# A change to a kernel

A Trainium2 kernel in raw Bass. Each change is traced through the code before it is run; then its result is given, and at the end why.

## The inputs

From the reference program:

~~~python
kernel_name = 'mk_xattn_ffn_d2_seqx_r4_43a457'
~~~

The reference program's inputs, by name, type and shape:

~~~text
x: float32 [16, 256, 256]
ctx_1024: float32 [16, 256, 256]
L0_xattn_igate_w: float32 [8, 768]
L0_xattn_igate_b: float32 [8]
L0_xattn_fgate_w: float32 [8, 768]
L0_xattn_fgate_b: float32 [8]
L0_xattn_ln_scale: float32 [256]
L0_ffn_gate_w: float32 [16, 256]
L0_ffn_Wg: float32 [16, 512, 256]
L0_ffn_Wu: float32 [16, 512, 256]
L0_ffn_Wd: float32 [16, 256, 512]
L0_ffn_Ws_g: float32 [512, 256]
L0_ffn_Ws_u: float32 [512, 256]
L0_ffn_Ws_d: float32 [256, 512]
L1_ffn_Wg: float32 [256, 8]
L1_ffn_bg: float32 [8]
L1_ffn_W1: float32 [8, 256, 1024]
L1_ffn_b1: float32 [8, 1024]
L1_ffn_W2: float32 [8, 1024, 256]
L1_ffn_b2: float32 [8, 256]
L1_ffn_gamma: float32 [256]
L1_ffn_beta: float32 [256]
~~~

## The kernel

This version passes the check below. Parts that the changes do not touch are left out, as marked.

~~~python
import numpy as np
import concourse.bass as bass
from concourse import mybir
from contextlib import ExitStack
FP = mybir.dt.float32
BF = mybir.dt.bfloat16
U32 = mybir.dt.uint32
I32 = mybir.dt.int32
FR = mybir.dt.float32r
ALU = mybir.AluOpType
ACT = mybir.ActivationFunctionType
AX = mybir.AxisListType
B, S, D, NH = 16, 256, 256, 8
N = B * S
E0, F0, CAP = 16, 512, 32
E1, H1 = 8, 1024
NT = N // 128
TS = 256
TILES = (2 * N + E1 * (TS - 1)) // TS
EPS = 1e-5
REG = N + TS
R32 = float(np.sqrt(32.0))
SLP = (E1 * REG + TS) // 128
class Sig:
    def __init__(self, sem):
        self.sem, self.n, self.end, self.at = sem, 0, 0, {}
    def up(self, *key, by=1):
        self.n += by
        self.at[key] = self.n
        return self.sem, by
    def of(self, *key):
        if not self.end:
            return self.sem, 1
        return self.sem, self.at[key]
    def all(self):
        return self.sem, self.end or 1
class Bank:
    def __init__(self, t):
        self.t, self.until = t, None
    def take(self, sig, *key):
        was, self.until = self.until, (sig, key)
        return was[0].of(*was[1]) if was else None
class Turns:
    def __init__(self, banks):
        self.banks, self.i, self.got = banks, -1, {}
    def take(self, use, sig, *key):
# ... lines 47 to 49 left out
        return bank.t, bank.take(sig, *key)
    def of(self, *use):
        return self.got.get(use, self.banks[0].t)
# ... lines 53 to 58 left out
        return 0
def build(nc, A, out):
    ctx = ExitStack()
    with ctx:
        sigs = []
        def sig(name):
            s = Sig(ctx.enter_context(nc.semaphore(name)))
            sigs.append(s)
            return s
        def ring(name, n):
            return [sig(f"{name}{i}") for i in range(n)]
        def dram(name, shape, dt=FP):
            return nc.dram_tensor(name, shape, dt, kind="Internal").ap()
        dM = dram("dM", [B, NH, S])
        dH = dram("dH", [N, D])
        dACC = dram("dACC", [N, D])
        dX3 = dram("dX3", [N, D])
        dZ = dram("dZ", [N + TS, D])
        dSL = dram("dSL", [E1 * REG + TS, 2])
        dOUT = dram("dOUT", [N + TS, D])
        quad = ctx.enter_context(nc.psum_tensor("quad", [128, 4, 512], FP))
        banks = [Bank(quad[:, i, :]) for i in range(4)]
        banks += [Bank(ctx.enter_context(nc.psum_tensor(f"pb{i}", [128, 512], FP))) for i in range(4, 8)]
        turns = []
        def in_turn(bs):
            turns.append(Turns(bs))
            return turns[-1]
        class Mem:
            def __init__(self):
                self.st = ExitStack()
            def sb(self, name, shape, dt=FP):
                return self.st.enter_context(nc.sbuf_tensor(name, shape, dt))
            def ring(self, name, n, shape, dt=FP):
                return [self.sb(f"{name}{i}", shape, dt) for i in range(n)]
        def rows(b):
            return slice(256 * b, 256 * b + 256)
        def by_chunk(t):
            return t.rearrange("(c p) d -> p c d", p=128)
        def to_all(a, n):
            return a.rearrange("(a n) -> a n", a=1).to_broadcast([128, n])
        G = Mem()
# ... lines 100 to 107 left out
        mhalf = G.sb("mhalf", [128, 1])
        const_g = sig("const_pool")
        stage_done = sig("stage_done")
# ... lines 111 to 157 left out
        small_ld, ws_ld, rw_ld = sig("small_loaded"), sig("shared_w_loaded"), sig("router_w_loaded")
# ... lines 159 to 162 left out
        nM_st = sig("max_stored")
# ... lines 164 to 166 left out
        pe_prep, pe_att = sig("pe_prep"), sig("pe_attend")
        pe_tail, pe_ffn = sig("pe_tail"), sig("pe_shared")
        v_w, a_w = sig("dve_weights"), sig("act_weights")
        v_prep, v_att, v_tail = sig("dve_prep"), sig("dve_attend"), sig("dve_tail")
        v_ffn, v_rt = sig("dve_shared"), sig("dve_route")
        a_prep, a_att, a_tail = sig("act_prep"), sig("act_attend"), sig("act_tail")
        a_ffn, a_rt = sig("act_shared"), sig("act_route")
        g_prep, g_att, g_tail, g_ffn = sig("pool_prep"), sig("pool_attend"), sig("pool_tail"), sig("pool_shared")
        misc = in_turn(banks[6:8])
        STEPS1 = range(-7, 20)
        def seq(b):
            return b if 0 <= b < B else None
        def to_norm(s):
            if s == -3:
                return 4, 5
            return (s + 8,) if s != -4 and 0 <= s + 8 < B else ()
        def pair_of(p):
            return p if 0 <= p < B // 2 else None
        def heads(b):
            return slice(32 * (b % 4), 32 * (b % 4) + 8)
        def pe_stage1(pe):
# ... lines 188 to 198 left out
            def gates(g):
                bank, was = misc.take(("gate", g), v_prep, "rows", g)
# ... lines 201 to 282 left out
            def up(p, f, m):
                if p or f:
                    pe.wait_ge(*(a_ffn.of("gelu", *prev(p, f)) if m == 0 else v_ffn.of("gf", *prev(p, f))))
                if f == 0 and m == 0:
                    pe.wait_ge(*v_tail.of(2 * p + 1, "Hl"))
                    if p == 0:
                        pe.wait_ge(*v_w.of("ws", 2))
                n = 0
                for w, x in ((wsh, Hh), (wsh, Hl), (wsl, Hh)):
                    for k in range(2):
                        ins = pe.matmul(banks[4 + m].t[:, :], w[:, m, 512 * k + 128 * f:512 * k + 128 * f + 128],
                                        x[p % 2][:, k, :], start=n == 0, stop=n == 5)
                        n += 1
                ins.then_inc(*pe_ffn.up("up", p, f, m))
# ... lines 297 to 398 left out
        def dve_stage1(v):
            v.memset(epsc[:, :], R32 * 1e-6).then_inc(*v_w.up("eps"))
            def norm_x(b):
                s = qsm[b % 2]
                v.wait_ge(*xp_ld[b % 4].of(b))
                for c in range(2):
                    ins = v.bn_stats(s[:, c, 0:6], xp[b % 4][:, c, :])
# ... lines 406 to 412 left out
            def norm_q(b):
                s = qsm[b % 2]
                v.wait_ge(*g_prep.of("r", b))
                for c in range(2):
                    ins = v.tensor_scalar(xp[b % 4][:, c, :], xp[b % 4][:, c, :], s[:, c, 6:7], s[:, c, 8:9], ALU.subtract, ALU.mult)
                ins.then_inc(*v_prep.up("q", b))
            def forget_1(g):
# ... lines 420 to 422 left out
                v.tensor_scalar(r_ig[:, :], bank[:, 0:256], gb[:, 0:1], None, ALU.add).then_inc(*v_prep.up("rows", g))
                v.wait_ge(*v_prep.of("z0", g))
                v.scalar_tensor_tensor(out=r_e[:, :], in0=r_z[:, :], scalar=-1.0, in1=r_z[:, :],
                                       op0=ALU.mult, op1=ALU.min).then_inc(*v_prep.up("e", g))
            def forget_2(g):
# ... lines 428 to 431 left out
                v.tensor_tensor_scan(r_cs[:, :], ones[:, 0:256], r_z[:, :], 0.0, ALU.mult, ALU.add).then_inc(*v_prep.up("cs", g))
# ... lines 433 to 437 left out
                v.tensor_scalar(r_nM[:, :], r_M[:, :], -1.0, None, ALU.mult).then_inc(*v_prep.up("nM", g))
                v.tensor_tensor(r_t[:, :], r_cs[:, :], r_M[:, :], ALU.add).then_inc(*v_prep.up("t", g))
            def weigh_scores(b, c):
# ... lines 441 to 443 left out
                for k in range(2):
                    s0 = 256 * c + 128 * k
                    d = Dm[b % 2][:, c, 4 * k:4 * k + 4, :]
                    v.tensor_tensor(d, quad[:, :, s0:s0 + 128], d, ALU.mult).then_inc(*v_att.up("C", b, c, k))
            def mask_state(b):
                v.wait_ge(*pe_att.of("KV", b))
                v.tensor_tensor(KV[b % 2][:, :, :, :], quad[:, 2, 0:264].rearrange("p (k h d) -> p k h d", k=2, h=4),
                                hm4[:, :].unsqueeze(1).unsqueeze(3).to_broadcast([128, 2, 4, 33]), ALU.mult).then_inc(*v_att.up("KV", b))
            def add_state(b):
                v.wait_ge(*pe_att.of("qKV", b))
                o = Oo[b % 2][:, 1, :, :]
                v.tensor_tensor(o, quad[:, 3, 0:264].rearrange("p (h d) -> p h d", h=8),
                                cols[b // 4 % 2][:, 5, heads(b)].unsqueeze(2).to_broadcast([128, 8, 33]), ALU.mult).then_inc(*v_att.up("O", b))
# ... lines 457 to 459 left out
            def tail_heads(b):
# ... lines 461 to 463 left out
                v.scalar_tensor_tensor(out=n_[:, 0, :, :], in0=o[:, :, :, 32], scalar=-1.0, in1=o[:, :, :, 32],
                                       op0=ALU.mult, op1=ALU.max).then_inc(*v_tail.up(b, "abs"))
# ... lines 466 to 471 left out
                v.tensor_tensor(h1[b % 2][:, :, :].rearrange("p c (h d) -> p (c h) d", h=8),
                                o[:, :, :, :].rearrange("p c h d -> p (c h) d")[:, :, 0:32],
                                n_[:, 0, :, :].rearrange("p c h -> p (c h)").unsqueeze(2).to_broadcast([128, 16, 32]),
                                ALU.mult).then_inc(*v_tail.up(b, "h"))
                v.wait_ge(*v_tail.of(b, "h"))
                for c in range(2):
                    ins = v.bn_stats(s[:, 0, c, 0:6], h1[b % 2][:, c, :])
# ... lines 479 to 486 left out
                for c in range(2):
                    ins = v.scalar_tensor_tensor(out=h1[b % 2][:, c, :], in0=h1[b % 2][:, c, :], scalar=s[:, 0, c, 6:7],
                                                 in1=lns[:, :], op0=ALU.subtract, op1=ALU.mult)
                ins.then_inc(*v_tail.up(b, "hw"))
            def tail_residual(b):
# ... lines 492 to 495 left out
                for c in range(2):
                    ins = v.scalar_tensor_tensor(out=x1[b % 6][:, c, :], in0=h1[b % 2][:, c, :], scalar=s[:, 0, c, 8:9],
                                                 in1=xr[b % 2][:, c, :], op0=ALU.mult, op1=ALU.add)
                ins.then_inc(*v_tail.up(b, "x1"))
                v.wait_ge(*v_tail.of(b, "x1"))
                for c in range(2):
                    ins = v.bn_stats(s[:, 1, c, 0:6], x1[b % 6][:, c, :])
# ... lines 503 to 507 left out
            def tail_norm(b):
# ... lines 509 to 513 left out
                for c in range(2):
                    ins = v.tensor_scalar(Ht[b % 2][:, c, :], x1[b % 6][:, c, :], s[:, 1, c, 6:7], s[:, 1, c, 8:9], ALU.subtract, ALU.mult)
# ... lines 516 to 521 left out
            def gate_up(p, f):
# ... lines 523 to 526 left out
                v.tensor_tensor(gf[:, :], gs[f % 2][:, :], banks[5].t[:, :], ALU.mult).then_inc(*v_ffn.up("gf", p, f))
# ... lines 528 to 533 left out
            def route_max(r):
# ... lines 535 to 538 left out
                v.tensor_tensor(l3, l3, sm1[:, :].unsqueeze(2).to_broadcast([128, 16, E0]), ALU.subtract).then_inc(*v_rt.up("sub", r))
            def route_prob(r):
# ... lines 541 to 546 left out
                v.tensor_tensor(l3, l3, sm1[:, :].unsqueeze(2).to_broadcast([128, 16, E0]), ALU.mult).then_inc(*v_rt.up("prob", r))
# ... lines 548 to 579 left out
            def gate_weights():
                v.wait_ge(*small_ld.all())
# ... lines 582 to 584 left out
            def other_weights():
                v.wait_ge(*rw_ld.all())
# ... lines 587 to 684 left out
        def act_stage1(a):
# ... lines 686 to 690 left out
            def forget_log(g):
# ... lines 692 to 694 left out
                a.activation(r_l[:, :], r_l[:, :], ACT.Ln, bias=ones[:, 0:1]).then_inc(*a_prep.up("ln", g))
            def forget_exp(g):
                a.wait_ge(*v_prep.of("t", g))
                a.activation(r_ee[:, :], r_t[:, :], ACT.Exp, scale=-1.0)
                a.activation(r_wf[:, 0:128], r_a[:, 0:128], ACT.Exp, bias=r_nM[:, 127:128])
                a.activation(r_wf[:, 128:256], r_nM[:, 128:256], ACT.Exp, bias=r_M[:, 127:128]).then_inc(*a_prep.up("wf", g))
            def cols_copy(g):
# ... lines 702 to 708 left out
                a.activation(cols[g % 2][:, 2:4, :], bank[:, 256:512].rearrange("p (i t) -> p i t", i=2), ACT.Identity,
                             scale=R32, bias=epsc[:, 0:1]).then_inc(*a_prep.up("cols", g, 0))
# ... lines 711 to 720 left out
            def decay(b, c):
# ... lines 722 to 729 left out
                for h in range(NH):
                    col = 32 * (b % 4) + h
                    ins = a.activation(Dm[b % 2][:, c, h, :], MB[b % 2][:, h, 128 * c:128 * c + 128], ACT.Exp,
                                       bias=cols[b // 4 % 2][:, c, col:col + 1])
# ... lines 734 to 769 left out
            for s in STEPS1:
# ... lines 771 to 774 left out
                if s % 2 == 0:
# ... lines 776 to 810 left out
                    if s == -4:
                        for m in range(3):
                            a.wait_ge(*ws_ld.all())
# ... lines 814 to 839 left out
        def pool_stage1(g):
# ... lines 841 to 844 left out
            g.memset(mhalf[:, :], -0.5).then_inc(*const_g.up("ones"))
# ... lines 846 to 861 left out
            def rsqrt(s, sig_, what, b):
                g.tensor_scalar(s[:, :, 9:10], s[:, :, 7:8], EPS, None, ALU.add).then_inc(*sig_.up(what + "+", b))
                g.wait_ge(*sig_.of(what + "+", b))
                g.tensor_tensor(s[:, :, 8:9], s[:, :, 9:10], mhalf[:, :].unsqueeze(1).to_broadcast([128, 2, 1]),
                                ALU.pow).then_inc(*sig_.up(what, b))
# ... lines 867 to 869 left out
            def weigh_v(b):
# ... lines 871 to 874 left out
                g.tensor_tensor(wV[b % 2][:, :, :], V[b % 2][:, 0, :, :],
                                cols[b // 4 % 2][:, 4, heads(b)].unsqueeze(2).to_broadcast([128, 8, 33]), ALU.mult).then_inc(*g_att.up("wV", b))
# ... lines 877 to 923 left out
        def sp_stage1(sp):
            def x_in(b):
                if b >= 4:
                    sp.wait_ge(*pe_prep.of("q", b - 4))
                sp.dma_start(xp[b % 4][:, :, :], by_chunk(A["x"][rows(b), :])).then_inc(*xp_ld[b % 4].up(b, by=16))
            def ctxT_in(b):
                if b >= 8:
                    sp.wait_ge(*pe_att.of("S", b - 8))
                sp.dma_start(cT[b % 8][:, :, :], A["ctxT"][:, rows(b)].rearrange("(k p) t -> p k t", p=128)
                             ).then_inc(*cT_ld[b % 8].up(b, by=16))
            def ctx_in(b):
                if b >= 2:
                    sp.wait_ge(*pe_att.of("KV", b - 2))
                sp.dma_start(cb[b % 2][:, :, :], by_chunk(A["ctx"][rows(b), :])).then_inc(*cb_ld[b % 2].up(b, by=16))
            def residual_in(b):
                if b >= 2:
                    sp.wait_ge(*v_tail.of(b - 2, "x1"))
                sp.dma_start(xr[b % 2][:, :, :], by_chunk(A["x"][rows(b), :])).then_inc(*xr_ld[b % 2].up(b, by=16))
            def max_out(g):
                sp.wait_ge(*v_prep.of("nM", g))
                for j in range(4):
                    sp.dma_start(dM[4 * g + j], r_nM[32 * j:32 * j + 8, :]).then_inc(*nM_st.up(g, by=16))
            def max_in(b):
# ... lines 947 to 950 left out
                sp.dma_start(MB[b % 2][:, :, :].rearrange("p h t -> p (h t)"),
                             to_all(dM[b].rearrange("h t -> (h t)"), NH * S)).then_inc(*MB_ld[b % 2].up(b, by=16))
            def h_out(b):
                sp.wait_ge(*v_tail.of(b, "Ht"))
                sp.dma_start(by_chunk(dH[rows(b), :]), Ht[b % 2][:, :, :]).then_inc(*H_st[b % 2].up(b, by=16))
            for b in range(4):
                x_in(b)
            for t, w in enumerate((A["igate_w"], A["fgate_w"])):
                sp.dma_start(gw0[:, t, :, :], w.rearrange("k p h -> p k h")).then_inc(*small_ld.up("w", t, by=16))
# ... lines 960 to 962 left out
            for t, w in enumerate((A["igate_b"], A["fgate_b"])):
                for j in range(4):
                    sp.dma_start(gb[32 * j:32 * j + 8, t:t + 1], w.rearrange("(n a) -> n a", a=1)).then_inc(*small_ld.up("b", t, j, by=16))
            sp.dma_start(lns[:, :], to_all(A["ln_scale"], D)).then_inc(*small_ld.up("ln", by=16))
            sp.dma_start(rw[:, :, :], A["gate_w"].rearrange("(k p) e -> p k e", p=128)).then_inc(*rw_ld.up("rw", by=16))
            def acc_out(p, tt):
                r0 = 512 * p + 128 * tt
                sp.wait_ge(*v_ffn.of("ys", p, tt))
                sp.dma_start(dACC[r0:r0 + 128, :], ys[tt][:, :]).then_inc(*acc_st[tt].up(p, by=16))
            for s in STEPS1:
                y, p = seq(s - 1), pair_of(s // 2 - 2)
                g = (s + 3) // 4 if s % 4 == 1 and 0 <= (s + 3) // 4 < 4 else None
                if s == -7:
                    for b in range(2, 5):
                        ctxT_in(b)
                    for m, (w, k) in enumerate((("Ws_g", 2), ("Ws_u", 2), ("Ws_d", 4))):
                        sp.dma_start(ws_raw(m).rearrange("p (k f) -> p k f", k=k),
                                     A[w].rearrange("(k p) f -> p k f", p=128)).then_inc(*ws_ld.up(m, by=16))
# ... lines 981 to 990 left out
                if 4 <= s + 10 < B:
# ... lines 992 to 1002 left out
            for s in (*acc_st, *H_st):
                sp.wait_ge(*s.all())
# ... lines 1005 to 1022 left out
        w1_ld = sig("w1_loaded")
        pe_ex, v_ex, a_ex = sig("pe_expert"), sig("dve_expert"), sig("act_expert")
# ... lines 1025 to 1036 left out
            def up(x, f, m):
                bank = banks[2 * m + f % 2]
                was = bank.take(*((a_ex, "gelu", x, f) if m == 0 else (v_ex, "gf", x, f)))
                if was:
                    pe.wait_ge(*was)
                if f == 0:
                    pe.wait_ge(*v_ex.of("w", x, m))
                if f == 0 and m == 0:
                    pe.wait_ge(*v_ex.of("xl", x, 3))
                n = 0
                for a_, b_ in ((ewh, xeh), (ewl, xeh), (ewh, xel)):
                    for k in range(2):
                        ins = pe.matmul(bank.t[:, :], a_[m][x % 2][:, 512 * k + 128 * f:512 * k + 128 * f + 128],
                                        b_[x % 2][:, k, :], start=n == 0, stop=n == 5)
                        n += 1
                ins.then_inc(*pe_ex.up("up", x, f, m))
# ... lines 1053 to 1078 left out
        def dve_stage2(v):
# ... lines 1080 to 1088 left out
            def gate_up(x, f):
                v.wait_ge(*a_ex.of("gelu", x, f))
                v.wait_ge(*pe_ex.of("up", x, f, 1))
                v.tensor_tensor(egf[f % 2][:, :], eg[f % 2][:, :], banks[2 + f % 2].t[:, :], ALU.mult).then_inc(*v_ex.up("gf", x, f))
# ... lines 1093 to 1111 left out
        def act_stage2(a):
# ... lines 1113 to 1134 left out
            def scaled(x, tt):
# ... lines 1136 to 1138 left out
                a.activation(ye[x % 2][:, tt, :], yb_ex.of(x, tt)[:, 0:256], ACT.Copy, scale=wJ[:, tt, x:x + 1]
# ... lines 1140 to 1159 left out
        def pool_stage2(g):
            def gather(x):
                if x >= 2:
                    g.wait_ge(*pe_ex.of("x", x - 2, 3))
                for bg in range(4):
                    g.indirect_dma_start(out=xe[x % 2][:, bg, :], out_offset=None, in_=dH[:, :],
                                         in_offset=bass.IndirectOffsetOnAxis(ap=idxJ[:, bg, x:x + 1], axis=0)
                                         ).then_inc(*ga_ld[x % 2].up(x, by=16))
            def scatter(x, tt):
# ... lines 1169 to 1171 left out
                g.indirect_dma_start(out=dACC[:, :], out_offset=bass.IndirectOffsetOnAxis(ap=idxJ[:, tt, x:x + 1], axis=0),
                                     in_=ye[x % 2][:, tt, :], in_offset=None, compute_op=ALU.add).then_inc(*sc_st[tt].up(x, by=16))
# ... lines 1174 to 1181 left out
            for s in sc_st:
                g.wait_ge(*s.all())
        def sp_stage2(sp):
            def w_load(x, m):
# ... lines 1186 to 1188 left out
                sp.dma_start(wraw[m][x % ring_][:, :].rearrange("p (k f) -> p k f", k=4 if m == 2 else 2),
                             A[("Wg", "Wu", "Wd")[m]][x].rearrange("(k p) f -> p k f", p=128)
                             ).then_inc(*ew_ld[m][x % ring_].up(x, by=16))
# ... lines 1192 to 1194 left out
            for x in range(E0):
# ... lines 1196 to 1198 left out
                if x % 2 == 0:
                    sp.dma_start(W1[:, x // 2, :, :], A["W1"][x // 2].rearrange("(k p) f -> p k f", p=128)).then_inc(*w1_ld.up(x, by=16))
# ... lines 1201 to 1203 left out
        FULL, PARTS = 2 * N // TS, E1 - 1
# ... lines 1205 to 1213 left out
        gam = M6.sb("gam", [128, D])
        bet = M6.sb("bet", [128, D])
# ... lines 1216 to 1226 left out
        x2 = M4.ring("x2", 4, [128, 4, D])
# ... lines 1228 to 1233 left out
        lg3 = M4.ring("lg3", 2, [128, 4, 8])
        v8 = M4.sb("v8", [128, 4, 8])
        i8 = M4.sb("i8", [128, 4, 8], U32)
        rt3 = M4.ring("rt3", 2, [128, 5, 4, 8])
        po = M4.ring("po", 2, [128, 4, 2], U32)
        mask3 = M4.sb("mask3", [128, 3, 128])
        before = M4.sb("before", [128, NT + 1, 8])
        ti = M4.sb("ti", [128, FULL], I32)
        t256 = M4.sb("t256", [128, FULL])
        cn = M4.sb("cn", [128, 6, 8])
        lo, hi, ov, key, own, val = (Q3[n // 4][:, n % 4, :].rearrange("p (t x) -> p t x", x=8) for n in range(6))
        code = M4.sb("code", [128, VISITS])
# ... lines 1246 to 1251 stand in the diff
        x3_st = ring("x3_stored", 4)
        z_st = ring("z_stored", 3)
        sx_st = ring("slots_written", 2)
        pe_l1, v_l1, a_l1, g_l1 = sig("pe_linear"), sig("dve_linear"), sig("act_linear"), sig("pool_linear")
        v_r3, c3_g = sig("dve_top2"), sig("pool_tables")
        sb3, qb3, tb3 = in_turn(banks[0:2]), in_turn(banks[2:4]), in_turn(banks[4:6])
        PAIRS = B // 2
        STEPS = range(PAIRS + 3)
        def at(j):
            return j if 0 <= j < PAIRS else None
        def chunks(b):
            return slice(2 * (b % 2), 2 * (b % 2) + 2)
        def pair_rows(j):
            return slice(512 * j, 512 * j + 512)
        def pe_stage3(pe):
# ... lines 1267 to 1278 left out
            def attend(b):
# ... lines 1280 to 1284 left out
                s, q_ = S3[b % 4], Q3[b // 2 % 2][:, chunks(b), :]
# ... lines 1286 to 1288 left out
            def z_transposed(b):
# ... lines 1290 to 1294 left out
                z = z3[b // 2 % 3][:, chunks(b), :]
# ... lines 1296 to 1299 left out
            def logits(j):
# ... lines 1301 to 1303 left out
                if j == 0:
                    pe.wait_ge(*r3_ld.all())
# ... lines 1306 to 1336 left out
        def dve_stage3(v):
# ... lines 1338 to 1343 left out
            v.tensor_scalar(slz[:, :, 1:2].bitcast(I32), sli[:, :].unsqueeze(2), N, None, ALU.add).then_inc(*v_r3.up("slz"))
            v.tensor_copy(io8f[:, :], io8[:, :])
            v.tensor_scalar(t256[:, :], ti[:, :], float(TS), None, ALU.mult).then_inc(*v_r3.up("tables"))
            v.wait_ge(*v_r3.of("tables"))
            v.tensor_scalar(cn[:, 4, :], io8f[:, :], -1.0, 7.0, ALU.mult, ALU.add)
            v.tensor_scalar(cn[:, 5, :], io8f[:, :], 65536.0 + REG, None, ALU.mult).then_inc(*v_r3.up("codes"))
            v.wait_ge(*v_r3.of("codes"))
            def mask_scores(b):
# ... lines 1352 to 1354 left out
                v.tensor_tensor(S3[b % 4][:, :, :], sb3.of(b)[:, 0:384].rearrange("p (m s) -> p m s", m=3),
                                mask3[:, :, :], ALU.mult).then_inc(*v_l1.up("S", b))
            def stats(s, t, to, j):
                for c in range(4):
                    ins = v.bn_stats(s[:, c, 0:6], t[:, c, :])
                ins.then_inc(*v_l1.up(to + "s", j))
                v.wait_ge(*v_l1.of(to + "s", j))
                for c in range(4):
                    ins = v.bn_aggr(s[:, c, 6:8], s[:, c, 0:6])
                ins.then_inc(*v_l1.up(to + "a", j))
                v.wait_ge(*v_l1.of(to + "a", j))
                v.tensor_scalar(s[:, :, 9:10], s[:, :, 7:8], EPS, None, ALU.add).then_inc(*v_l1.up(to + "v", j))
            def shift(s, to, j):
                v.wait_ge(*g_l1.of(to, j))
                if to == "x":
                    v.tensor_scalar(s[:, :, 11:12], s[:, :, 8:9], 1.0, None, ALU.add)
                v.scalar_tensor_tensor(out=s[:, :, 10:11], in0=s[:, :, 6:7], scalar=-1.0, in1=s[:, :, 8:9],
                                       op0=ALU.mult, op1=ALU.mult).then_inc(*v_l1.up(to + "b", j))
            def x_stats(j):
# ... lines 1374 to 1376 left out
                stats(xsm[j % 2], x2[j % 4], "x", j)
            def add_attention(b):
                x = x2[b // 2 % 4][:, chunks(b), :]
# ... lines 1380 to 1383 left out
            def z_stats(j):
# ... lines 1385 to 1387 left out
                stats(zsm[j % 2], x2[j % 4], "z", j)
            def add_bias(j):
                v.wait_ge(*pe_l1.of("l", j))
                v.tensor_tensor(lg3[j % 2][:, :, :], banks[6].t[:, 0:32].rearrange("p (c x) -> p c x", c=4),
                                bgr[:, :].unsqueeze(1).to_broadcast([128, 4, 8]), ALU.add).then_inc(*v_l1.up("l", j))
# ... lines 1393 to 1395 left out
            def pick(p):
# ... lines 1397 to 1410 left out
                for k in range(2):
                    ins = v.tensor_tensor(oh[:, k, :, :], i8f[:, :, k:k + 1].to_broadcast([128, 4, 8]),
                                          io8f[:, :].unsqueeze(1).to_broadcast([128, 4, 8]), ALU.is_equal)
# ... lines 1414 to 1420 left out
            def slots(p):
# ... lines 1422 to 1425 left out
                v.scalar_tensor_tensor(out=slot, in0=io8f[:, :].unsqueeze(1).to_broadcast([128, 4, 8]), scalar=float(REG),
                                       in1=banks[7].t[:, 0:32].rearrange("p (c x) -> p c x", c=4),
                                       op0=ALU.mult, op1=ALU.add).then_inc(*v_r3.up(p, "place"))
                if p >= 2:
                    v.wait_ge(*sx_st[p % 2].of(p - 2))
                v.tensor_copy(en[p % 2][:, :, :, 1].bitcast(I32), tok[:, 4 * p:4 * p + 4].unsqueeze(2).to_broadcast([128, 4, 2]))
# ... lines 1432 to 1434 left out
                v.tensor_tensor(oh[:, :, :, :], oh[:, :, :, :], slot.unsqueeze(1).to_broadcast([128, 2, 4, 8]),
                                ALU.mult).then_inc(*v_r3.up(p, "ohp"))
                v.wait_ge(*v_r3.of(p, "w0"))
                v.tensor_tensor(en[p % 2][:, :, 1, 0:1], i8f[:, :, 3:4], en[p % 2][:, :, 0, 0:1], ALU.mult)
# ... lines 1439 to 1447 left out
            shift(xsm[0], "x", 0)
            for i in STEPS:
# ... lines 1450 to 1455 left out
                if at(i + 1) is not None:
                    shift(xsm[(i + 1) % 2], "x", i + 1)
                if at(i - 3) is not None:
                    slots(i - 3)
                if at(i - 1) is not None:
                    shift(zsm[(i - 1) % 2], "z", i - 1)
# ... lines 1462 to 1464 left out
                if at(i - 2) is not None:
                    if i == 2:
                        v.wait_ge(*r3_ld.all())
# ... lines 1468 to 1472 left out
            def per_row(t):
                return t[:, :].unsqueeze(2).to_broadcast([128, FULL, 8])
            def per_expert(k):
                return cn[:, k, :].unsqueeze(1).to_broadcast([128, FULL, 8])
            v.tensor_tensor_scan(cn[:, 1, :], ones[:, 0:8], cn[:, 2, :], 0.0, ALU.mult, ALU.add).then_inc(*v_r3.up("ends"))
# ... lines 1478 to 1487 left out
            v.scalar_tensor_tensor(out=key[:, :, :], in0=ov[:, :, :], scalar=8.0, in1=per_expert(4), op0=ALU.mult, op1=ALU.add).then_inc(*v_r3.up("key"))
# ... lines 1489 to 1496 left out
            v.tensor_tensor(hi[:, :, :], own[:, :, :], lo[:, :, :], ALU.mult).then_inc(*v_r3.up("own rows"))
            v.wait_ge(*v_r3.of("own rows"))
# ... lines 1499 to 1512 left out
            v.tensor_tensor_scan(lo[:, :, :].rearrange("p t x -> p (t x)"), ones[:, :], flat, 0.0, ALU.mult, ALU.add).then_inc(*v_r3.up("rank"))
# ... lines 1514 to 1517 left out
            v.tensor_tensor(val[:, :, :], val[:, :, :], own[:, :, :], ALU.mult).then_inc(*v_r3.up("part rows"))
            v.wait_ge(*v_r3.of("part rows"))
            v.wait_ge(*v_r3.of("rank"))
            for j in range(PARTS):
                ins = v.scalar_tensor_tensor(out=picked[j // 4][:, j % 4, :], in0=lo[:, :, :].rearrange("p t x -> p (t x)"), scalar=float(j + 1),
                                             in1=val[:, :, :].rearrange("p t x -> p (t x)"), op0=ALU.is_equal, op1=ALU.mult)
# ... lines 1524 to 1530 left out
        def act_stage3(a):
            a.dma_start(w1r[:, :, :], A["L1g"].rearrange("(k p) e -> p k e", p=128)).then_inc(*r3_ld.up("w", by=16))
            a.dma_start(bgr[:, :], to_all(A["bg"], E1)).then_inc(*r3_ld.up("b", by=16))
            a.wait_ge(*c3_g.of("zer"))
            for d_ in (dOUT, dZ):
                a.dma_start(by_chunk(d_[N:N + TS, :]), zer[:, :, :]).then_inc(*init_st.up("zer", by=16))
            a.wait_ge(*v_r3.of("slz"))
            a.dma_start(dSL.rearrange("(p r) e -> p r e", p=128), slz[:, :, :]).then_inc(*init_st.up("slots", by=16))
            def normed(dst, src, s, to, key, j):
                a.wait_ge(*v_l1.of(to + "b", j))
                for c in range(4):
                    ins = a.activation(dst[:, c, :], src[:, c, :], ACT.Identity, scale=s[:, c, 8:9], bias=s[:, c, 10:11])
# ... lines 1543 to 1549 left out
            def add_q(j):
                x, s = x2[j % 4], xsm[j % 2]
                a.wait_ge(*a_l1.of("Q", j))
                for c in range(4):
                    ins = a.activation(x[:, c, :], x[:, c, :], ACT.Identity, scale=s[:, c, 11:12], bias=s[:, c, 10:11])
# ... lines 1555 to 1559 left out
            def queries(j):
                if j >= 2:
                    a.wait_ge(*pe_l1.of("Q", 2 * j - 3))
                normed(Q3[j % 2], x2[j % 4], xsm[j % 2], "x", "Q", j)
                add_q(j)
            queries(0)
            for i in STEPS:
# ... lines 1567 to 1571 left out
                if at(i - 1) is not None:
                    j = i - 1
                    if j >= 3:
                        a.wait_ge(*z_st[j % 3].of(j - 3))
                    normed(z3[j % 3], x2[j % 4], zsm[j % 2], "z", "z", j)
                if at(i - 2) is not None:
                    gap_exp(i - 2)
        def pool_stage3(g):
# ... lines 1580 to 1585 left out
            def rsqrt(s, to, j):
                g.wait_ge(*v_l1.of(to + "v", j))
                g.tensor_tensor(s[:, :, 8:9], s[:, :, 9:10], mhalf[:, :].unsqueeze(1).to_broadcast([128, 4, 1]), ALU.pow).then_inc(*g_l1.up(to, j))
            def slots_out(p, c):
                if p == 0 and c == 0:
                    g.wait_ge(*init_st.all())
                if c == 0:
                    g.wait_ge(*v_r3.of(p, "po"))
                for k in range(2):
                    g.indirect_dma_start(out=dSL[:, :], out_offset=bass.IndirectOffsetOnAxis(ap=po[p % 2][:, c, k:k + 1], axis=0),
                                         in_=en[p % 2][:, c, k, :], in_offset=None).then_inc(*sx_st[p % 2].up(p, by=16))
# ... lines 1597 to 1607 left out
            slots_out(PAIRS - 1, 3)
            for s in sx_st:
                g.wait_ge(*s.all())
        def sp_stage3(sp):
            def ctxT_in(j):
                if j >= 2:
                    sp.wait_ge(*pe_l1.of("S", 2 * j - 3))
                sp.dma_start(c3T[j % 2][:, :, :], A["ctxT"][:, pair_rows(j)].rearrange("(k p) t -> p k t", p=128)).then_inc(*ct_ld[j % 2].up(j, by=16))
            def x_in(j):
                if j >= 4:
                    sp.wait_ge(*x3_st[j % 4].of(j - 4))
                    sp.wait_ge(*a_l1.of("z", j - 4))
                sp.dma_start(x2[j % 4][:, :, :], by_chunk(dACC[pair_rows(j), :])).then_inc(*x2_ld[j % 4].up(j, by=16))
            x_in(0)
            ctxT_in(0)
            ctxT_in(1)
            for j in range(1, 4):
                x_in(j)
            for i in STEPS:
# ... lines 1627 to 1633 stand in the diff
                    sp.wait_ge(*a_l1.of("z", j))
                    for d_ in (dZ, dOUT):
                        sp.dma_start(by_chunk(d_[pair_rows(j), :]), z3[j % 3][:, :, :]).then_inc(*z_st[j % 3].up(j, by=16))
                if i >= 1 and at(i + 3) is not None:
# ... lines 1638 to 1644 stand in the diff
        xs = M7.ring("xs", 3, [128, 2, D])
        es = M7.ring("es", 6, [128, 2, 2])
        xh = M7.ring("xh", 2, [128, 2, TS], FR)
        xl = M7.ring("xl", 2, [128, 2, TS], FR)
        gl = M7.ring("gl", 3, [128, 2, TS])
        hh = M7.ring("hh", 2, [128, 4, TS], FR)
        hl = M7.ring("hl", 2, [128, 4, TS], FR)
        wh = M7.ring("wh", 3, [128, 1024], FR)
        wl = M7.ring("wl", 3, [128, 1024], FR)
        b1c = M7.ring("b1c", 6, [128, 8])
        b2c = M7.ring("b2c", 4, [128, D])
        y1 = M7.ring("y1", 2, [128, 2, D])
        w1f = W1[:, :, :, :].rearrange("p x k f -> p (x k) f")
        w2f = W2[:, :, :, :].rearrange("p x k f -> p (x k f)")
        es_ld = ring("tile_loaded", 6)
# ... lines 1660 to 1666 stand in the diff
        for i in range(VISITS):
            UNITS.append((i, 1, 0))
            if i:
                UNITS.append((i - 1, 2, 1))
            UNITS += [(i, 1, 1), (i, 2, 0)]
        UNITS.append((VISITS - 1, 2, 1))
        UNIT = {u: n for n, u in enumerate(UNITS)}
        def hidden(i, half):
            return (2 * i + half) % 2
        def width(i):
            return TS if ORDER[i] < FULL else TS // 2
        def blocks(i):
# ... lines 1679 to 1690 left out
            def up(i, half):
                n = UNIT[i, 1, half]
                vh, vl = (t[n % 3][:, :].rearrange("p (k f) -> p k f", k=2) for t in (wh, wl))
                for q_ in range(2):
                    bank, was = ab4.take((i, half, q_), a_t, "gelu", i, half, q_)
                    if was:
                        pe.wait_ge(*was)
                    if q_ == 0:
                        pe.wait_ge(*v_t.of("w", n))
                        if half == 0:
                            pe.wait_ge(*v_t.of("xl", i))
                    for c in range(2):
                        fs = slice(128 * (2 * q_ + c), 128 * (2 * q_ + c) + 128)
                        m = 0
                        for ww, xx in ((vh, xh), (vh, xl), (vl, xh)):
                            for k in range(2):
                                ins = pe.matmul(bank[:, TS * c:TS * c + width(i)], ww[:, k, fs], xx[i % 2][:, k, 0:width(i)], start=m == 0, stop=m == 5)
                                m += 1
                    ins.then_inc(*pe_t.up("up", i, half, q_))
# ... lines 1710 to 1745 left out
        def dve_stage4(v):
# ... lines 1747 to 1771 left out
            for n, (i, kind, half) in enumerate(UNITS):
# ... lines 1773 to 1782 left out
                elif half == 1:
                    v.wait_ge(*pe_t.of("dn", i, 1))
                    v.wait_ge(*b2_ld[i % 4].of(i))
                    if i >= 2:
                        v.wait_ge(*sy_st.of(i - 2))
# ... lines 1788 to 1791 left out
                    v.tensor_scalar(y1[i % 2][:, tt, :], y1[i % 2][:, tt, :], es[i % 6][:, tt, 0:1], None, ALU.mult).then_inc(*v_t.up("yw", i))
        def act_stage4(a):
# ... lines 1794 to 1813 left out
            for n, (i, kind, half) in enumerate(UNITS):
                if n + 2 < len(UNITS):
                    w_high(n + 2)
                if kind == 1:
                    for q_ in range(2):
# ... lines 1819 to 1826 left out
                        for c in range(2):
                            cc = 4 * half + 2 * q_ + c
                            ins = a.activation(g_[:, c, 0:width(i)], ab4.of(i, half, q_)[:, TS * c:TS * c + width(i)], ACT.Gelu, bias=b1c[i % 6][:, cc:cc + 1])
# ... lines 1830 to 1836 left out
                elif half == 1 and width(i) == TS:
                    a.wait_ge(*v_t.of("y", i, 0))
                    a.activation(y1[i % 2][:, 0, :], y1[i % 2][:, 0, :], ACT.Copy, scale=es[i % 6][:, 0, 0:1]).then_inc(*a_t.up("yw", i))
        def pool_stage4(g):
            def gather(i):
                if i >= 3:
                    g.wait_ge(*pe_t.of("x", i - 3))
                g.wait_ge(*es_ld[i % 6].of(i))
                for c in blocks(i):
                    g.indirect_dma_start(out=xs[i % 3][:, c, :], out_offset=None, in_=dZ[:, :],
                                         in_offset=bass.IndirectOffsetOnAxis(ap=es[i % 6][:, c, 1:2].bitcast(U32), axis=0)
                                         ).then_inc(*gz_ld[i % 3].up(i, by=16))
            for i in range(3):
                gather(i)
# ... lines 1851 to 1856 stand in the diff
                        g.wait_ge(*sy_st.of(i - 1))
# ... lines 1858 to 1863 stand in the diff
                    sp.wait_ge(*sy_st.of(i - 6))
                    sp.wait_ge(*a_t.of("gelu", i - 6, 1, 1))
                r = sp.value_load(te[0:1, 1, ORDER[i]:ORDER[i] + 1], min_val=0, max_val=E1 * REG)
                sp.dma_start(es[i % 6][:, 0:len(blocks(i)), :], dSL[bass.ds(r, width(i)), :].rearrange("(c p) d -> p c d", p=128)).then_inc(*es_ld[i % 6].up("s", i, by=16))
                r = sp.value_load(te[0:1, 0, ORDER[i]:ORDER[i] + 1], min_val=0, max_val=E1 - 1)
                sp.dma_start(b1c[i % 6][:, :], A["b1"][bass.ds(r, 1), :, :].rearrange("a p c -> (a p) c")).then_inc(*es_ld[i % 6].up(i, by=16))
# ... lines 1870 to 1963 stand in the diff
        M3.st.close()
        def end_of_stage(e, n):
            e.drain().then_inc(stage_done.sem, 1)
            e.wait_ge(stage_done.sem, 5 * n)
# ... lines 1968 to 1993 stand in the diff
        for s in sigs:
            s.n, s.end = 0, s.n
        for b in banks:
            b.until = None
        for t in turns:
            t.i = -1
        block = ctx.enter_context(nc.Block())
        block.tensor(tensor_program)
        block.vector(vector_program)
        block.scalar(scalar_program)
        block.gpsimd(gpsimd_program)
        block.sync(sync_program)
def kernel(**inputs):
# ... lines 2007 to 2010 left out
    arrays = {
        "x": i["x"].reshape(N, D),
        "ctx": i["ctx_1024"].reshape(N, D),
        "ctxT": t(i["ctx_1024"].reshape(N, D)),
# ... lines 2015 to 2025 left out
        "gamma": i["L1_ffn_gamma"], "beta": i["L1_ffn_beta"],
# ... lines 2027 to 2033 left out
    out = nc.dram_tensor("out_0", [N, D], FP, kind="ExternalOutput").ap()
    build(nc, aps, out)
    r = _run(nc, [maps], core_ids=[0])
    return r.results[0]["out_0"].reshape(B, S, D)
~~~

## The check

Each version is built for the chip and then run in the instruction-level simulator with its race detector on. The run must end, and the outputs must be finite and agree with the reference within bounds. A version can fail by a data race, a semaphore race, a deadlock, NaN or inf, wrong values, a read of memory that it has not written, or a refusal by the build. The simulator fills memory that was never written with NaN and refuses most reads of bytes that still belong to an earlier tile. The race detector takes semaphore waits and drains, with what follows from them, as order. Queue order serves between TensorE's matmuls and transposes, except in the row-tile case below; on another engine it does not order a compute instruction's write after an earlier compute instruction's read, whatever the distance. It also counts as data races, when nothing orders them, two engines on one PSUM bank and 32-partition quadrant, reads included; two matmuls from different row tiles of one tiling mode into one bank and quadrant; and two Pool instructions in which different Q7 cores both read or both write the same 16 partitions, the cores being counted from each operand's start partition. A wait on an engine's compute instruction covers its earlier compute instructions. Most reads of SBUF or PSUM bytes last written under another tensor's name are refused, padding included.

## Change 1, to the kernel above

~~~diff
--- before.py
+++ after.py
@@ -1246,6 +1246,7 @@
         codi = M4.sb("codi", [128, VISITS], I32)
         top = M4.sb("top", [128, FULL])
         picked = [zT[n][:, :, :].rearrange("p k (j t) -> p (k j) t", j=2) for n in range(2)]
+        ln_ld, beta_st = sig("final_w_loaded"), sig("beta_added")
         r3_ld, w2_ld, init_st = sig("top2_w_loaded"), sig("w2_loaded"), sig("slots_cleared")
         ct_ld = ring("ctxT_loaded", 2)
         x2_ld = ring("x2_loaded", 4)
@@ -1627,7 +1628,7 @@
                 if at(i - 1) is not None:
                     j = i - 1
                     sp.wait_ge(*v_l1.of("x3", 2 * j + 1))
-                    sp.dma_start(by_chunk(dX3[pair_rows(j), :]), x2[j % 4][:, :, :]).then_inc(*x3_st[j % 4].up(j, by=16))
+                    sp.dma_start(by_chunk(out[pair_rows(j), :]), x2[j % 4][:, :, :]).then_inc(*x3_st[j % 4].up(j, by=16))
                 if at(i + 2) is not None:
                     ctxT_in(i + 2)
                 if at(i - 1) is not None:
@@ -1638,7 +1639,9 @@
                     x_in(i + 3)
                 if at(i) is not None:
                     sp.dma_start(W2[:, i, :, :], A["W2"][i].rearrange("(k p) f -> p k f", p=128)).then_inc(*w2_ld.up(i, by=16))
-            for s in (w1_ld, w2_ld, *x3_st, *z_st):
+            sp.dma_start(gam[:, :], to_all(A["gamma"], D)).then_inc(*ln_ld.up("g", by=16))
+            sp.dma_start(bet[:, :], to_all(A["beta"], D)).then_inc(*ln_ld.up("b", by=16))
+            for s in (w1_ld, w2_ld, ln_ld, *x3_st, *z_st):
                 sp.wait_ge(*s.all())
         M4.st.close()
         M7 = Mem()
@@ -1660,7 +1663,6 @@
         gz_ld = ring("tile_x_gathered", 3)
         b2_ld = ring("tile_b2_loaded", 4)
         sy_st = sig("tile_y_added")
-        ln_ld = sig("final_w_loaded")
         pe_t, v_t, a_t = sig("pe_tile"), sig("dve_tile"), sig("act_tile")
         ab4 = in_turn(banks[1:4])
         UNITS = []
@@ -1851,6 +1853,9 @@
             for i in range(VISITS):
                 if i + 3 < VISITS:
                     gather(i + 3)
+                if 0 <= i - 4 < B:
+                    g.dma_start(by_chunk(out[rows(i - 4), :]), bet[:, :].unsqueeze(1).to_broadcast([128, 2, D]), accum_op=ALU.add
+                                ).then_inc(*beta_st.up(i - 4, by=16))
                 for tt in reversed(blocks(i)):
                     g.wait_ge(*(v_t if tt == blocks(i)[-1] else a_t).of("yw", i))
                     if i and tt == blocks(i)[-1]:
@@ -1858,6 +1863,7 @@
                     g.indirect_dma_start(out=dOUT[:, :], out_offset=bass.IndirectOffsetOnAxis(ap=es[i % 6][:, tt, 1:2].bitcast(U32), axis=0),
                                          in_=y1[i % 2][:, tt, :], in_offset=None, compute_op=ALU.add).then_inc(*sy_st.up(i, by=16))
             g.wait_ge(*sy_st.all())
+            g.wait_ge(*beta_st.all())
         def sp_stage4(sp):
             for i in range(VISITS):
                 if i >= 6:
@@ -1870,94 +1876,80 @@
                 if i >= 4:
                     sp.wait_ge(*v_t.of("y", i - 4, blocks(i - 4)[-1]))
                 sp.dma_start(b2c[i % 4][:, :], A["b2"][bass.ds(r, 1), :].to_broadcast([128, D])).then_inc(*b2_ld[i % 4].up(i, by=16))
-            sp.dma_start(gam[:, :], to_all(A["gamma"], D)).then_inc(*ln_ld.up("g", by=16))
-            sp.dma_start(bet[:, :], to_all(A["beta"], D)).then_inc(*ln_ld.up("b", by=16))
-            sp.wait_ge(*ln_ld.all())
         M7.st.close()
         M8 = Mem()
-        fsm = M8.ring("fsm", 4, [128, 2, 16])
-        zc = M8.ring("zc", 12, [128, 2, D])
-        xc = M8.ring("xc", 8, [128, 2, D])
-        nc_ = M8.ring("nc", 4, [128, 2, D])
-        yc = M8.ring("yc", 4, [128, 2, D])
-        fz_ld = ring("moe_loaded", 12)
-        fx_ld = ring("x3_loaded", 8)
-        out_st = ring("out_stored", 4)
+        fsm = M8.ring("fsm", PAIRS, [128, 4, 16])
+        zc = M8.ring("zc", PAIRS, [128, 4, D])
+        nc_ = M8.ring("nc", 4, [128, 4, D])
+        fz_ld = ring("moe_loaded", B)
+        out_st = ring("out_added", 4)
         v_f, a_f, g_f = sig("dve_final"), sig("act_final"), sig("pool_final")
-        def x3_of(b):
-            return xc[b % 8]
         def dve_stage5(v):
-            def stats(b):
-                s = fsm[b % 4]
-                if b >= 4:
-                    v.wait_ge(*a_f.of("n", b - 4))
-                v.wait_ge(*fz_ld[b % 12].of(b))
-                for c in range(2):
-                    ins = v.bn_stats(s[:, c, 0:6], zc[b % 12][:, c, :])
-                ins.then_inc(*v_f.up("s", b))
-                v.wait_ge(*v_f.of("s", b))
-                for c in range(2):
+            def stats(j):
+                s = fsm[j]
+                for c in range(4):
+                    if c % 2 == 0:
+                        v.wait_ge(*fz_ld[2 * j + c // 2].of())
+                    ins = v.bn_stats(s[:, c, 0:6], zc[j][:, c, :])
+                ins.then_inc(*v_f.up("s", j))
+                v.wait_ge(*v_f.of("s", j))
+                for c in range(4):
                     ins = v.bn_aggr(s[:, c, 6:8], s[:, c, 0:6])
-                ins.then_inc(*v_f.up("a", b))
-                v.wait_ge(*v_f.of("a", b))
-                v.tensor_scalar(s[:, :, 9:10], s[:, :, 7:8], EPS, None, ALU.add).then_inc(*v_f.up("v", b))
-            def shift(b):
-                s = fsm[b % 4]
-                v.wait_ge(*g_f.of("r", b))
+                ins.then_inc(*v_f.up("a", j))
+                v.wait_ge(*v_f.of("a", j))
+                v.tensor_scalar(s[:, :, 9:10], s[:, :, 7:8], EPS, None, ALU.add).then_inc(*v_f.up("v", j))
+            def shift(j):
+                s = fsm[j]
+                v.wait_ge(*g_f.of("r", j))
                 v.scalar_tensor_tensor(out=s[:, :, 10:11], in0=s[:, :, 6:7], scalar=-1.0, in1=s[:, :, 8:9],
-                                       op0=ALU.mult, op1=ALU.mult).then_inc(*v_f.up("b", b))
+                                       op0=ALU.mult, op1=ALU.mult).then_inc(*v_f.up("b", j))
             def scale(b):
+                n = nc_[b // 2 % 4][:, chunks(b), :]
                 v.wait_ge(*a_f.of("n", b))
-                v.tensor_tensor(nc_[b % 4][:, :, :], nc_[b % 4][:, :, :], gam[:, :].unsqueeze(1).to_broadcast([128, 2, D]),
-                                ALU.mult).then_inc(*v_f.up("g", b))
-            def total(b):
-                v.wait_ge(*v_f.of("g", b))
-                v.wait_ge(*g_f.of("x", b))
-                if b >= 4:
-                    v.wait_ge(*out_st[b % 4].of(b - 4))
-                v.tensor_tensor(yc[b % 4][:, :, :], nc_[b % 4][:, :, :], x3_of(b)[:, :, :], ALU.add).then_inc(*v_f.up("y", b))
-            for i in range(B + 3):
-                if i < B:
-                    stats(i)
-                if 0 <= i - 2 < B:
-                    scale(i - 2)
-                if 0 <= i - 1 < B:
-                    shift(i - 1)
-                if 0 <= i - 2 < B:
-                    total(i - 2)
+                v.tensor_tensor(n, n, gam[:, :].unsqueeze(1).to_broadcast([128, 2, D]), ALU.mult).then_inc(*v_f.up("y", b))
+            for j in range(PAIRS + 1):
+                if j < PAIRS:
+                    stats(j)
+                if j == 1:
+                    v.wait_ge(*ln_ld.all())
+                if j:
+                    scale(2 * j - 2)
+                if j < PAIRS:
+                    shift(j)
+                if j:
+                    scale(2 * j - 1)
         def act_stage5(a):
+            for j in range(PAIRS):
+                s = fsm[j]
+                a.wait_ge(*v_f.of("b", j))
+                for c in range(4):
+                    b = 2 * j + c // 2
+                    if c % 2 == 0 and j >= 4:
+                        a.wait_ge(*out_st[b % 8 // 2].of(b - 8))
+                    ins = a.activation(nc_[j % 4][:, c, :], zc[j][:, c, :], ACT.Identity, scale=s[:, c, 8:9], bias=s[:, c, 10:11])
+                    if c % 2:
+                        ins.then_inc(*a_f.up("n", b))
+        def pool_stage5(g):
+            def add(b):
+                g.wait_ge(*v_f.of("y", b))
+                g.dma_start(by_chunk(out[rows(b), :]), nc_[b // 2 % 4][:, chunks(b), :], accum_op=ALU.add
+                            ).then_inc(*out_st[b // 2 % 4].up(b, by=16))
+            for j in range(PAIRS):
+                s = fsm[j]
+                g.wait_ge(*v_f.of("v", j))
+                g.tensor_tensor(s[:, :, 8:9], s[:, :, 9:10], mhalf[:, :].unsqueeze(1).to_broadcast([128, 4, 1]), ALU.pow).then_inc(*g_f.up("r", j))
+                if j:
+                    add(2 * j - 2)
+                    add(2 * j - 1)
+            add(B - 2)
+            add(B - 1)
+            for s in out_st:
+                g.wait_ge(*s.all())
+        def sp_stage5(sp):
+            sp.wait_ge(*sy_st.all())
             for b in range(B):
-                s = fsm[b % 4]
-                a.wait_ge(*v_f.of("b", b))
-                if b >= 4:
-                    a.wait_ge(*v_f.of("y", b - 4))
-                for c in range(2):
-                    ins = a.activation(nc_[b % 4][:, c, :], zc[b % 12][:, c, :], ACT.Identity, scale=s[:, c, 8:9], bias=s[:, c, 10:11])
-                ins.then_inc(*a_f.up("n", b))
-        def pool_stage5(g):
-            for b in range(B):
-                s = fsm[b % 4]
-                g.wait_ge(*v_f.of("v", b))
-                g.tensor_tensor(s[:, :, 8:9], s[:, :, 9:10], mhalf[:, :].unsqueeze(1).to_broadcast([128, 2, 1]), ALU.pow).then_inc(*g_f.up("r", b))
-                g.wait_ge(*fx_ld[b % 8].of(b))
-                x = x3_of(b)
-                g.tensor_tensor(x[:, :, :], x[:, :, :], bet[:, :].unsqueeze(1).to_broadcast([128, 2, D]), ALU.add).then_inc(*g_f.up("x", b))
-        def sp_stage5(sp):
-            def load(b):
-                if b >= 12:
-                    sp.wait_ge(*a_f.of("n", b - 12))
-                sp.dma_start(zc[b % 12][:, :, :], by_chunk(dOUT[rows(b), :])).then_inc(*fz_ld[b % 12].up(b, by=16))
-                if b >= 8:
-                    sp.wait_ge(*v_f.of("y", b - 8))
-                sp.dma_start(xc[b % 8][:, :, :], by_chunk(dX3[rows(b), :])).then_inc(*fx_ld[b % 8].up(b, by=16))
-            for b in range(8):
-                load(b)
-            for b in range(B):
-                if b + 8 < B:
-                    load(b + 8)
-                sp.wait_ge(*v_f.of("y", b))
-                sp.dma_start(by_chunk(out[rows(b), :]), yc[b % 4][:, :, :]).then_inc(*out_st[b % 4].up(b, by=16))
-            for s in out_st:
+                sp.dma_start(zc[b // 2][:, chunks(b), :], by_chunk(dOUT[rows(b), :])).then_inc(*fz_ld[b].up(by=16))
+            for s in fz_ld:
                 sp.wait_ge(*s.all())
         M8.st.close()
         M6.st.close()
@@ -1968,26 +1960,27 @@
         def tensor_program(pe):
             for n, stage in enumerate((pe_stage1, pe_stage2, pe_stage3, pe_stage4)):
                 stage(pe)
-                end_of_stage(pe, n + 1)
+                if n < 3:
+                    end_of_stage(pe, n + 1)
         def vector_program(v):
             for n, stage in enumerate((dve_stage1, dve_stage2, dve_stage3, dve_stage4, dve_stage5)):
                 stage(v)
-                if n < 4:
+                if n < 3:
                     end_of_stage(v, n + 1)
         def scalar_program(a):
             for n, stage in enumerate((act_stage1, act_stage2, act_stage3, act_stage4, act_stage5)):
                 stage(a)
-                if n < 4:
+                if n < 3:
                     end_of_stage(a, n + 1)
         def gpsimd_program(g):
             for n, stage in enumerate((pool_stage1, pool_stage2, pool_stage3, pool_stage4, pool_stage5)):
                 stage(g)
-                if n < 4:
+                if n < 3:
                     end_of_stage(g, n + 1)
         def sync_program(sp):
             for n, stage in enumerate((sp_stage1, sp_stage2, sp_stage3, sp_stage4, sp_stage5)):
                 stage(sp)
-                if n < 4:
+                if n < 3:
                     end_of_stage(sp, n + 1)
         for program in (tensor_program, vector_program, scalar_program, gpsimd_program, sync_program):
             program(Quiet())
~~~

### Trace

1. Hunks in order.
 - Stage-3 declarations: `ln_ld` moves up; `beta_st` is new.
 - SP stage 3: the x2 store goes to `out[pair_rows(j), :]` instead of `dX3`, still on `x3_st[j % 4]`.
 - SP stage 3 tail: loads of `gam` and `bet` on `ln_ld`, added to the closing waits.
 - Stage-4 declarations: the old `ln_ld` is gone.
 - Pool stage 4: accumulating DMAs of `bet` into `out`, on `beta_st`, plus `beta_st.all()`.
 - SP stage 4: the old gamma/beta loads and their wait are gone.
 - Stage 5: pairs instead of batches; `fsm` ×8, `zc` ×8, `nc_` ×4; `xc`, `yc`, `fx_ld` gone; `fz_ld` has 16 semaphores; `out_st` counts accumulating DMAs into `out`.
 - Programs: the barrier after stage 4 is gone on all five engines.

2. `gam` and `bet` are loaded a stage earlier. Do their bytes belong to something else in stage 3? They come from `M6.sb`, allocated before the M4 tensors, and M6 closes only after M8. SP ends stage 3 with waits on `ln_ld` (two DMAs, 32), then the drain and `end_of_stage`. Pool's read of `bet` in stage 4 and DVE's read of `gam` in stage 5 are both behind that. Closed by `for s in (w1_ld, w2_ld, ln_ld, *x3_st, *z_st)`.

3. Store of x3 to `out`. For j=0, SP waits for `v_l1.of("x3", 1)`, then writes rows 0 to 511; j=7 writes 3584 to 4095. All 4096 rows are written once. `x_in` still waits on `x3_st[j % 4].of(j - 4)` before slot reuse. The completions are awaited before the third barrier. No printed reader of `dX3` remains.

4. Beta additions. VISITS indexes FULL + PARTS = 32 + 7 = 39 visits by the printed constants, so i = 4..19 gives b = 0..15: each 256-row block receives beta once. The instruction is issued from Pool, where the Trainium skill's DMA page places accumulation. The source repeats with step 0 and the destination names each element once, which the same page permits. The destination was written in stage 3, behind the barrier. The sixteen DMAs share `beta_st`, but the only wait is for all 256, so no partial value is tested. Pool passes it before any stage-5 addition to `out`, so the two read-modify-writes of one row are ordered.

5. Removed barrier: can M8 writes hit live M7 bytes? SP's first stage-5 instruction is `sp.wait_ge(*sy_st.all())`. The first scatter of visit 38, the last visit, waits on `v_t` "yw" of that visit. That DVE instruction follows the wait on `pe_t.of("dn", i, 1)`, hence the last matmuls, which need the last gelus, weights and gathers. ACT's last `a_t` "yw" for a full visit is waited for by its own scatter. `y1` is read by scatters counted in `sy_st`, and `es` too. SP itself issues es/b1c/b2c loads, whose readers waited for them. Then DVE writes `fsm[j]` only after `fz_ld`, Pool writes it after `v_f` "v", and ACT writes `nc_` after `v_f` "b"; all descend from that wait. PE has no stage 5 and no M8 operand. `dOUT` is complete before its read for the same reason.

6. Space: `zc` is 8 × 4096 B, `nc_` 4 × 4096 B and `fsm` 8 × 256 B, 51200 B in all. The old set held 28 tiles of 2048 B plus small statistics, 57344 B and more. Less than before. Semaphores in stage 5 also fall in number, from 12+8+4 to 16+4, with one `beta_st` added.

7. `fz_ld[b].up(by=16)` uses the empty key, and `.of()` asks for the empty key: value 16. One DMA per semaphore. DVE for j=0 waits on fz_ld[0] before c=0 and fz_ld[1] before c=2. j=7 uses 14 and 15. Sound.

8. Does the stage-5 ring deadlock? DVE j=0: stats, shift(0) waiting for Pool's r 0. j=1: stats(1), scale(0), shift(1), scale(1). Pool j=1: r 1, then add(0), add(1), needing y 0 and y 1; DVE reaches y 1 after shift(1), which needs r 1, already issued. j=4: ACT waits on additions 0 and 1, issued in Pool's j=1 trip. Last trip j=8: scale(14), scale(15), then add(14), add(15). No cycle.

9. The new semaphore `out_st`. Pool runs `add(2 * j - 2)` and `add(2 * j - 1)`, each `.then_inc(*out_st[b // 2 % 4].up(b, by=16))`. b=0 and b=1 both use out_st[0], with recorded values 16 and 32; b=8 and b=9 take it to 48 and 64. Between add(0) and add(1) Pool waits only for `v_f.of("y", 1)`, nothing about add(0)'s completion. Both are therefore in flight together.

10. The reader is ACT: `if c % 2 == 0 and j >= 4: a.wait_ge(*out_st[b % 8 // 2].of(b - 8))`. For j=4, c=0, b=8: index 8 % 8 // 2 = 0, `of(0)` = 16. For c=2, b=9: index 0, `of(1)` = 32. Can 16 be reached by something other than add(0)? The Trainium skill's DMA page says each DMA's semaphore climbs by ones from up to 16 engines and that two in-flight DMAs sharing one semaphore let a wait for the first pass on the second's increments. Pool queue order does not order completions. Nothing serialises add(1) behind add(0), so 16 may be made of both, or of add(1) alone.

11. Is some other order hiding it? ACT's j=4 entry waits on `v_f` "b" 4, which follows Pool's r 4. Pool had issued add(0) and add(1) by then, but issue is not completion. No engine waits on out_st[0] before ACT does. The wait for 16 is ambiguous on every schedule. Its consequence is that ACT overwrites nc_[0] chunks 0 and 1 while add(0) may still be reading them. The same holds at b=10, 12 and 14. The older waits contrast: `sy_st.of(i - 1)` takes the total after both blocks of a visit, and Pool waits for it before the next visit's scatter.

12. Values: out = x3 + beta + gamma × norm(z), the same sum. Pool's `mhalf` broadcast to [128, 4, 1] matches the stage-3 form.

13. Weighing: the removed barrier, the early constants and the accumulations into `out` are all ordered. The one fault is the intermediate wait `out_st[...].of(b - 8)` with two unordered DMAs raising the same semaphore. It is a wait that different increments can meet, with a possible data race on `nc_` as its result. The forecast is that the semaphore race is reported first.

Verdict before the run: it fails with a semaphore race (chance of passing: 9 in 100).

### Result

The version failed with a semaphore race.

~~~text
SemaphoreRace: Activation (I-18731) waits for semaphore $224 out_added0 >= 16, which can be met by Pool (I-20612) (incremented it to 16) and also by Pool (I-20614) (incremented it to 32): on hardware the wait may pass after either.
~~~

## Trying a fix

Steps 9 and 10 found it: Activation's wait for `out_added0` >= 16 is b=8's `of(0)`, and Pool's increments to 16 and 32 are `add(0)` and `add(1)`. A repair must wait once per pair for both; `of(b - 7)` asks for 32, 16 more than `of(b - 8)`.

~~~diff
--- before.py
+++ after.py
@@ -1925,6 +1925,6 @@
                 for c in range(4):
                     b = 2 * j + c // 2
-                    if c % 2 == 0 and j >= 4:
-                        a.wait_ge(*out_st[b % 8 // 2].of(b - 8))
+                    if c == 0 and j >= 4:
+                        a.wait_ge(*out_st[j % 4].of(b - 7))
                     ins = a.activation(nc_[j % 4][:, c, :], zc[j][:, c, :], ACT.Identity, scale=s[:, c, 8:9], bias=s[:, c, 10:11])
                     if c % 2:
~~~

At j=4 the wait asks for 32, which needs both additions in full; `add(8)` and `add(9)` descend from ACT's writes behind that wait, so they cannot fill the count. One wait covers all four chunks. Both additions were issued in Pool's j=1 trip, so no cycle appears. No memory or semaphore is added. The remaining risk is a hidden fault around the removed barrier, which the traced dependencies make unlikely. Chance of passing: 88 in 100.

The patched version passed the check.

The run confirms that one wait for the pair's total satisfies the check; nothing was run on a chip. The patch cures the fault. It gives up an overlap: ACT's chunks 0 and 1 now wait for the odd batch's addition too. The try's "must wait once per pair for both" is too strong: one semaphore per batch would also do. The same edit removes the separate intermediate wait for 32.

## Why change 1 failed

The rule is that an increment which a wait did not count must be ordered after that wait, or after the increments it counted; the Trainium skill's DMA page gives the hazard of two DMAs in flight on one semaphore. Before the change each `out_st[b % 4]` took one store per batch, and `total(b)` waited for the store of b - 4 before the next store on that semaphore could be issued.

A chip could be harmed (not run). Each DMA posts +1 from all 16 engines, so eight engines finished with both make 16 while others still read `nc_[0]`, chunks 0 and 1, for `add(0)`; ACT then overwrites them. The message speaks of either increment alone; the page's strongly ordered increments support the mixed case.

The trace in hindsight. The forecast was right; steps 9 and 10 decided it. Step 9 says "Both are therefore in flight together": they can be, but y 1 may arrive after `add(0)` has completed. Step 11's "ambiguous on every schedule" goes too far for the same reason: no order excludes the ambiguity, but where `add(0)` has completed before `add(1)` is issued, the first 16 is `add(0)`'s own. Step 10 says "or of add(1) alone": on the same 16 engines each strongly ordered increment lands after that engine's earlier writes, so 16 is likely made by `add(0)` alone or by a mixture, not by `add(1)` alone. Step 13 says "The one fault is the intermediate wait": ACT's wait for 32 at b=9 was listed and not tested. `add(8)` needs n 8, which precedes that wait, and is not ordered after `add(1)`, so it could feed it too. In the patched version the wait for 32 comes before n 8, which closes this. Steps 4 and 5 used 39 visits and M7 readers partly from left-out lines. The patched version keeps the early loads, beta additions and removed barrier, so the check accepts them together.

To carry over. When a change puts more than one DMA on a semaphore, check each wait for an intermediate value: every increment that the wait does not count must be ordered after that wait or after the increments that it counts.
